# A change to a kernel

A Trainium2 kernel in raw Bass. Each change is traced through the code before it is run; then its result is given, and at the end why.

## The inputs

From the reference program:

~~~python
kernel_name = 'mk_gnn_ffn_d2_gnn_r8_ac5d8b'
~~~

The reference program's inputs, by name, type and shape:

~~~text
x: float32 [1250, 1024]
src: int32 [41250]
dst: int32 [41250]
edge_weight: float32 [41250]
L0_gnn_bias: float32 [1024]
L0_ffn_wg: float32 [1024, 8]
L0_ffn_w1: float32 [8, 1024, 512]
L0_ffn_b1: float32 [8, 512]
L0_ffn_w2: float32 [8, 512, 1024]
L0_ffn_b2: float32 [8, 1024]
L1_gnn_W: float32 [1024, 1024]
L1_gnn_b: float32 [1024]
L1_ffn_w1: float32 [4096, 1024]
L1_ffn_w2: float32 [1024, 4096]
~~~

## The kernel

This version passes the check below. Parts that the changes do not touch are left out, as marked.

~~~python
from contextlib import ExitStack
import concourse.bass as bass
from concourse import mybir
F32 = mybir.dt.float32
F16 = mybir.dt.float16
F8 = mybir.dt.float8e4
I32 = mybir.dt.int32
I16 = mybir.dt.int16
U32 = mybir.dt.uint32
ALU = mybir.AluOpType
ACT = mybir.ActivationFunctionType
AX = mybir.AxisListType
P = 128
N = 1250
D = 1024
NT = (N + P - 1) // P
LAST = N - (NT - 1) * P
NP = NT * P
KD = D // P
# ... lines 20 to 23 left out
WB = 8
# ... lines 25 to 31 left out
NE = 8
HID = 512
CAP = 2 * ((N + NE - 1) // NE)
SM = [P, P, CAP - 2 * P]
KH = HID // P
FH = 4096
KF = FH // P
SX = 1024.0
SW = 256.0
SH = 64.0
MAGIC = 12582912.0
LN_EPS = 1e-5
Q_EPS = 1e-5
class Steps:
    def __init__(self, eng, sem, base=0):
        self.eng, self.sem, self.base, self.n = eng, sem, base, 0
    def at(self, base):
        self.base, self.n = base, 0
    def inc(self, ins):
        ins.then_inc(self.sem, 1)
        self.n += 1
    def wait(self):
        self.eng.wait_ge(self.sem, self.base + self.n)
def build_kernel(nc, x_in, src_in, dst_in, ew_in, bias0_in, wg_in, w1_in, b1_in, w2_in, b2_in,
                 gw_in, gb_in, f1_in, f2_in, out):
    ctx = ExitStack()
    with ctx:
        OFF_X = (nc.sbuf_base + 31) // 32 * 32
        OFF_MISC = OFF_X + NT * D * 4
        OFF_AT = OFF_MISC + 14336
        OFF_LN = OFF_AT + NT * NP * 3
        OFF_BIG = OFF_LN + 26624
        END = nc.sbuf_usable_end // 32 * 32
        OFF_HS = END - 2 * NT * D * 2
# ... lines 66 to 68 left out
        def sb(area, name, shape, dt):
            n = 1
            for d in shape[1:]:
                n *= d
            size = (n * (2 if dt == F16 else 1 if dt == F8 else 4) + 31) // 32 * 32
            off = cur[area]
            cur[area] = off + size
            assert cur[area] <= lim[area], (area, name, cur[area] - lim[area])
            return nc.alloc_sbuf_tensor_at(name, shape, dt, offset=off)
        def restart(area, off):
            cur[area] = off
        def sem(name):
            return ctx.enter_context(nc.semaphore(name))
        x = sb("x", "x", [P, NT, D], F32)
        id16 = sb("misc", "id16", [P, P], F16)
        id32 = sb("misc", "id32", [P, P], F32)
        tri = sb("misc", "tri", [P, P], F16)
        ones16 = sb("misc", "ones16", [P, P], F16)
        ones32 = sb("misc", "ones32", [P, P], F32)
        bias_b = sb("misc", "bias_b", [P, D], F32)
        stats = sb("misc", "stats", [P, 2, 6], F32)
        mv_one = sb("misc", "mv_one", [P, 2], F32)
        mv = sb("misc", "mv", [P, NT, 2], F32)
        rstd = sb("misc", "rstd", [P, NT], F32)
        rtmp = sb("misc", "rtmp", [P, 2], F32)
        consts = sb("misc", "consts", [P, 4], F32)
        rounds_i = sb("misc", "rounds_i", [1, 2], I32)
        abs_acc = sb("misc", "abs_acc", [P, 32], F32)
        sw = sb("misc", "sw", [P, 8], F32)
        gates = sb("misc", "gates", [P, 2, NT], F32)
        slot_i = sb("misc", "slot_i", [P, 2 * NT], I32)
        tok_i = sb("misc", "tok_i", [P, 3 * NE], I32)
        b1c = sb("misc", "b1c", [P, NE, KH], F32)
        dinv = sb("misc", "dinv", [P, 3, NT], F32)
        fs = sb("misc", "fs", [P, 2, 16], F32)
        hm = sb("misc", "hm", [P, 2, 8], F32)
        wg32 = sb("misc", "wg32", [P, KD, NE], F32)
        wgs = sb("misc", "wgs", [P, KD, 2 * NE], F16)
        misc_mark = cur["misc"]
        w_at = sb("misc", "w_at", [P, 2, 2], F32)
        w_mid = sb("misc", "w_mid", [P, 2], F32)
        w_neg = sb("misc", "w_neg", [P, 2], F32)
        offs = sb("misc", "offs", [P, 4], F32)
        cur0 = sb("misc", "cur0", [P, 2], F32)
        start_f = sb("misc", "start_f", [P, 2], F32)
        nom = sb("misc", "nom", [P, 2], F32)
        far = sb("misc", "far", [P, 2], F32)
        pos = sb("misc", "pos", [P, 2], F32)
        idx_i = sb("misc", "idx_i", [P, 2], I32)
        zero = sb("misc", "zero", [P, 1], F32)
        flag = sb("misc", "flag", [P, 8], F32)
        flag16 = sb("misc", "flag16", [P, 2], F16)
        xn = sb("ln", "xn", [P, 2, D], F32)
        xh = sb("ln", "xh", [P, 2, D], F16)
        xl = sb("ln", "xl", [P, 2, D], F16)
        xth = sb("ln", "xth", [P, 2, KD, P], F16)
        xtl = sb("ln", "xtl", [P, 2, KD, P], F16)
        restart("ln", OFF_LN)
        st_c = sb("ln", "st_c", [P, NT, RING], F16)
        st_w = sb("ln", "st_w", [P, KD, RING], F32)
        pk = sb("ln", "pk", [P, 2, 4, CAPW], F16)
        seen = sb("ln", "seen", [P, 2, CAPW], F32)
        restart("ln", OFF_LN)
# ... lines 132 to 137 stand in the diff
        wt_l = sb("big", "wt_l", [P, KD, D], F16)
        abs_in = sb("big", "abs_in", [P, 2, 2048], F32)
        g_dst = sb("big", "g_dst", [P, 2, CAPW], I32)
        g_src = sb("big", "g_src", [P, 2, CAPW], I32)
        g_w = sb("big", "g_w", [P, 2, CAPW], F32)
        s_hi = sb("big", "s_hi", [P, CAPW], I32)
        s_lo = sb("big", "s_lo", [P, CAPW], I32)
        k_q = sb("big", "k_q", [P, CAPW], F32)
        k_v = sb("big", "k_v", [P, CAPW], F32)
        k_t = sb("big", "k_t", [P, CAPW], F32)
        k_z = sb("big", "k_z", [P, CAPW], F32)
        iota_f = sb("big", "iota_f", [P, CAPW], F32)
        tab = sb("big", "tab", [P, 2, 4, 2 * P], F16)
        iota_j = sb("big", "iota_j", [P, P, SLOTS], F16)
        big_mark = cur["big"]
        o_src = sb("big", "o_src", [P, 2, 2 * WB // SLOTS, P, SLOTS], F16)
        o_key = sb("big", "o_key", [P, 2, 2 * WB // SLOTS, 156, SLOTS], F16)
        restart("big", big_mark)
        nat_i = sb("big", "nat_i", [P, 3, P + 1], I32)
        nat_h = sb("big", "nat_h", [P, 3, P + 2], F16)
        nat_e = sb("big", "nat_e", [P, 3, 2], F32)
        thr = sb("big", "thr", [P, NTH], F16)
        under = sb("big", "under", [P, 3, NTH], F16)
        edge = sb("big", "edge", [P, 3, NTH], F16)
        lt = sb("big", "lt", [P, 4, P], F32)
        inv = sb("big", "inv", [P, 3, P], F16)
        restart("big", OFF_BIG)
        wstage = sb("big", "wstage", [P, 4, 2048], F32)
        w1h = sb("big", "w1h", [P, KD, HID], F16)
        w1l = sb("big", "w1l", [P, KD, HID], F16)
        w2h = sb("big", "w2h", [P, KH, D], F16)
        w2l = sb("big", "w2l", [P, KH, D], F16)
        xdh = sb("big", "xdh", [P, KD, CAP], F16)
        xdl = sb("big", "xdl", [P, KD, CAP], F16)
        hth = sb("big", "hth", [P, KH, CAP], F16)
        htl = sb("big", "htl", [P, KH, CAP], F16)
        ht32 = sb("big", "ht32", [P, 2, CAP], F32)
# ... lines 175 to 181 left out
        lmax = sb("ln", "lmax", [P, NT, 8], F32)
        lidx = sb("ln", "lidx", [P, NT, 8], U32)
        lidf = sb("ln", "lidf", [P, NT, 8], F32)
        mask = sb("ln", "mask", [P, 2, NT, NE], F16)
        tot_e = sb("ln", "tot_e", [P, NE, 2 * NT], F32)
        scan_o = sb("ln", "scan_o", [P, NE, 2 * NT], F32)
        loc3 = sb("ln", "loc3", [P, 2 * NT, NE], F32)
        rt = sb("ln", "rt", [P, 12, 2 * NT], F32)
        oh_lo = sb("ln", "oh_lo", [P, 2 * NT, P], F16)
        oh_hi = sb("ln", "oh_hi", [P, 2 * NT, 3 * NE], F16)
        oh_hi2 = sb("ln", "oh_hi2", [P, 2 * NT, 3 * NE], F16)
        restart("big", OFF_HS)
        xs_all = sb("big", "xs_all", [P, NT, 2 * D], F16)
        restart("big", OFF_BIG)
        gwt_h = sb("big", "gwt_h", [P, KD, D], F16)
        gwt_l = sb("big", "gwt_l", [P, KD, D], F16)
        h32 = sb("big", "h32", [P, D], F32)
        back_a = sb("big", "back_a", [P, 3, D], F32)
        restart("big", END - 4 * D)
        back_b = sb("big", "back_b", [P, D], F32)
        back = [back_a[:, 0, :], back_a[:, 1, :], back_a[:, 2, :], back_b[:, :]]
# ... lines 203 to 218 stand in the diff
        restart("wide", stage_mark)
        xn_f = sb("wide", "xn_f", [P, 2, D], F32)
        xq = sb("wide", "xq", [P, 2, D], F16)
        cur["late"] = OFF_AT
        hf = sb("late", "hf", [P, 2, FH], F32)
        restart("big", OFF_HS)
        hq = sb("big", "hq", [P, FH], F16)
        hqt = sb("big", "hqt", [P, KF, P], F16)
        out_t = sb("big", "out_t", [P, 2, D], F32)
        xqt = sb("big", "xqt", [P, 2, KD, P], F16)
        ps = ctx.enter_context(nc.psum_tensor("ps", [P, 8, 512], F32))
        def bank16(b):
            return ps[:, b, :].bitcast(F16)
# ... lines 232 to 270 left out
        s_abs = sem("s_abs")
# ... lines 272 to 293 left out
        s_wl = sem("s_wl")
        s_g = [sem(f"s_gx{i}") for i in range(3)]
        s_gth, s_gtl = sem("s_gth"), sem("s_gtl")
# ... lines 297 to 299 left out
        s_hh = sem("s_hh")
        s_hl = sem("s_hl")
        s_g2 = sem("s_g2")
# ... lines 303 to 308 stand in the diff
        s_gnh, s_gnl = sem("s_gnh"), sem("s_gnl")
        s_wtp = sem("s_wtp")
        s_wth, s_wtl = sem("s_wth"), sem("s_wtl")
        s_deg = sem("s_deg")
        s_degp = sem("s_degp")
        s_dinv = sem("s_dinv")
        s_dinv2 = sem("s_dinv2")
# ... lines 316 to 318 left out
        s_swp = sem("s_swp")
        s_swm = sem("s_swm")
# ... lines 321 to 344 left out
        def last_of(i, n, k=1):
            return isinstance(i, int) and i >= n - k
        def hold(eng):
            eng.sem_inc(s_held, 1)
        def pairs(eng, body, n=NT, peeled=2):
            if peeled < n:
                with eng.Fori(0, (n - peeled) // 2) as j:
                    for u in range(2):
                        body(2 * j + u, u)
            for i in range(n - peeled, n):
                body(i, i % 2)
        def ring(b):
            return slice(b * WB * WIN % RING, b * WB * WIN % RING + WB * WIN)
# ... lines 358 to 361 left out
        def piece(pos):
            return slice(4 + 2 * (pos % 2), 6 + 2 * (pos % 2))
        @block.sync
# ... lines 365 to 370 stand in the diff
                sp.dma_start(nat_i[:, a, :], bass.AP(tensor=dst_in.tensor, offset=dst_in.offset + a * P * P,
                                                     ap=[[P, P], [1, P + 1]])).then_inc(s_edges, 16)
            sp.wait_ge(s_pad, 1)
            n = ROWS - 1 - 2 * P
            sp.dma_start(nat_i[0:n, 2, :], bass.AP(tensor=dst_in.tensor, offset=dst_in.offset + 2 * P * P,
# ... lines 376 to 397 left out
            with sp.Fori(0, 8) as j:
                for u in range(2):
                    sp.wait_ge(s_abs, 2 * j + u + 1)
# ... lines 401 to 412 left out
                sp.wait_ge(s_xl, R_MOE + i + 1)
                sp.dma_start(rows_d[i], xs_all[:, i, :]).then_inc(s_xstore, 16)
            sp.wait_ge(s_toki, 1)
# ... lines 416 to 439 stand in the diff
            f2v = f2_in.rearrange("(j u p) (b d) -> b j u p d", p=P, u=4, b=4)
            with sp.Fori(0, KD) as j:
                for u in range(4):
# ... lines 443 to 450 left out
            def result(i, u):
                sp.wait_ge(s_f2r, i + 1)
                if last_of(i, NT):
                    sp.dma_start(out[(NT - 1) * P:N, :], out_t[0:LAST, u, :]).then_inc(s_out[u], 16)
                else:
                    sp.dma_start(res[i], out_t[:, u, :]).then_inc(s_out[u], 16)
# ... lines 457 to 462 stand in the diff
            g = nc.gpsimd
            ok = dict(allow_small_or_imprecise_dtypes=True)
            g.iota(thr[:, :], [[WIN, NTH]], base=0, channel_multiplier=0, **ok).then_inc(s_iota, 1)
# ... lines 466 to 468 left out
            g.memset(at_h[:, :, :].rearrange("p t c -> p (t c)").bitcast(F32), 0.0).then_inc(s_zero, 1)
            g.iota(iota_f[:, :], [[1, CAPW]], base=0, channel_multiplier=0, **ok).then_inc(s_iota, 1)
            g.memset(ones16[:, :], 1.0).then_inc(s_iota, 1)
# ... lines 472 to 485 left out
            for k, v in enumerate((LN_EPS, -0.5, SX, 1.0)):
                g.memset(consts[:, k:k + 1], v).then_inc(s_const, 1)
            g.memset(ones32[:, :], 1.0).then_inc(s_const, 1)
# ... lines 489 to 493 left out
            def rstd_tile(n, i, k):
                one = bass.ds(i, 1)
                pool.wait_ge(s_stat, n + 1)
                g.tensor_tensor(rtmp[:, 0:1], mv[:, one, 1], consts[:, 0:1], ALU.add).then_inc(s_pl, 1)
                pool.wait_ge(s_pl, 2 * n + 1)
                g.tensor_tensor(rtmp[:, 1:2], rtmp[:, 0:1], consts[:, 1:2], ALU.pow).then_inc(s_pl, 1)
                pool.wait_ge(s_pl, 2 * n + 2)
                g.tensor_tensor(rstd[:, one], rtmp[:, 1:2], consts[:, k:k + 1], ALU.mult).then_inc(s_rstd, 1)
# ... lines 502 to 512 left out
            def biased(i):
                pool.wait_ge(s_xn, R_GNN0 + i + 1)
                g.tensor_tensor(x[:, i, :], x[:, i, :], bias_b[:, :], ALU.add).then_inc(s_biased, 1)
# ... lines 516 to 536 left out
            for n in range(3 * NE):
                m = SM[n % 3]
                if n >= 3:
                    pool.wait_ge(s_gtl, n - 2)
# ... lines 541 to 548 stand in the diff
                    pool.wait_ge(s_mix, n - 3)
# ... lines 550 to 558 stand in the diff
            with pool.Fori(0, NT) as i:
                rstd_tile(3 * NT + i, i, 3)
        @block.tensor
        def _(pe):
            mm, tr = nc.tensor.matmul, nc.tensor.transpose
            pe.sem_inc(s_piece, 1)
            pe.sem_inc(s_mm, 1)
            pe.sem_inc(s_g2, 1)
            pe.sem_inc(s_wtp, 2)
            pe.sem_inc(s_ft, 2)
# ... lines 569 to 578 left out
            mm(ps[0:1, 7, 0:2], flag16[:, 0:1], ones16[:, 0:2], start=True, stop=True).then_inc(s_flagp, 1)
# ... lines 580 to 690 left out
            def logits_of(i, u):
# ... lines 692 to 695 left out
                for k in range(KD):
                    for a, lhs in enumerate((xth, xtl)):
                        last = mm(ps[:, 6 + u, 0:2 * NE], lhs[:, u, k, :], wgs[:, k, :],
# ... lines 699 to 703 left out
            mm(ps[:, 0, 0:2 * NT * NE], tri[:, :], masks, start=True, stop=True)
            mm(ps[:, 1, 0:2 * NT * NE], ones16[:, :], masks, start=True, stop=True).then_inc(s_cum, 1)
            pe.wait_ge(s_ohr, 1)
# ... lines 707 to 712 stand in the diff
                pe.wait_ge(s_g[s], 16 * e + 16)
                for part, (b, read, done) in enumerate(((4, s_gch, s_gth), (5, s_gcl, s_gtl))):
                    pe.wait_ge(read, n + 1)
                    hold(pe)
                    for k in range(KD):
# ... lines 718 to 723 stand in the diff
                pe.wait_ge(s_wl, 4 * e + 2)
                for hb in range(KH):
                    pe.wait_ge(s_g1r, 4 * e + hb + 1)
                    for k in range(KD):
                        for a, (lhs, rhs) in enumerate(((w1h, xdh), (w1h, xdl), (w1l, xdh))):
# ... lines 729 to 736 stand in the diff
                            gathered(e + 1, 2 * s + h)
                        pe.wait_ge(s_g2r, 6 * e + 2 * s + h + 1)
                        for k in range(KH):
                            if s == 0 and h == 0:
                                pe.wait_ge(s_hl, 2 + 4 * e + k + 1)
                                hold(pe)
                            for a, (lhs, rhs) in enumerate(((hth, w2h), (hth, w2l), (htl, w2h))):
                                last = mm(ps[0:m, (2 * s + h) % 3, :], lhs[:, k, s * P:s * P + m],
# ... lines 745 to 772 stand in the diff
            pe.wait_ge(s_hsh, NT)
            pe.wait_ge(s_hsl, 1 + NT)
            def weight_piece(n):
                pe.wait_ge(s_fq, 4 + n + 1)
                pe.wait_ge(s_fc, n + 1)
                for k in range(KD):
                    last = tr(bank16(4 + n % 4)[:, k * P:(k + 1) * P], fq[:, n % 2, k * P:(k + 1) * P], id16[:, :])
# ... lines 780 to 840 left out
        def _(act):
            cp = nc.scalar.activation
            act.sem_inc(s_bev, 2)
            act.sem_inc(s_absr, 2)
            act.sem_inc(s_abs, 2)
            act.sem_inc(s_gch, 1)
            act.sem_inc(s_g1r, 2)
            act.sem_inc(s_wth, 1)
            act.sem_inc(s_fc, 4)
            act.sem_inc(s_ge, 4)
            def packed(r, k):
                act.wait_ge(s_gat[k], 48 * r + 48)
                cp(pk[:, k, 2, :], g_w[:, k, :], ACT.Copy, scale=SW).then_inc(s_pka, 1)
                act.wait_ge(s_slo, 2 * r + k + 1)
                cp(pk[:, k, 1, :], s_lo[:, :], ACT.Copy).then_inc(s_pka, 1)
# ... lines 856 to 869 left out
            def abs_round(r, m):
                act.wait_ge(s_absinr[m % 2], 128 * r + 16 * (m // 2) + 16)
                cp(abs_in[:, m % 2, :], abs_in[:, m % 2, :], ACT.Abs, accum_out=abs_acc[:, m:m + 1]).then_inc(s_absr, 1)
            def abs_piece(m, u):
                act.wait_ge(s_absin[u], 8 * m - 8 * u + 16)
                hold(act)
                cp(abs_in[:, u, :], abs_in[:, u, :], ACT.Abs, accum_out=abs_acc[:, bass.ds(16 + m, 1)]).then_inc(s_abs, 1)
            def counts(r, t, part):
# ... lines 878 to 881 left out
                cp(at_h[:, t, first * P:past * P], flat[:, 0:(past - first) * P], ACT.Copy).then_inc(s_pa, 1)
            def weights(r, t):
                pos = place(t, 1)
                act.wait_ge(s_piece, 1 + PLACES * r + pos + 1)
                cp(wt_h[:, t, :], ps[:, piece(pos), :].rearrange("p b c -> p (b c)"), ACT.Copy).then_inc(s_pa, 1)
            act.wait_ge(s_nil, 1)
            for old in (wt_h, wt_l):
                cp(old[:, :, :].rearrange("p t d -> p (t d)").bitcast(F32), zero[:, 0:1].to_broadcast([P, KD * D // 2]),
                   ACT.Copy).then_inc(s_zero, 1)
            act.wait_ge(s_iota, 4)
            act.wait_ge(s_rows, 1)
            with act.Fori(0, act.value_load(rounds_i[0:1, 0:1], min_val=1, max_val=FINAL)) as r:
                act.wait_ge(s_idx, r + 1)
                for k in range(2):
                    cp(seen[:, k, :], iota_f[:, :], ACT.Square, bias=far[:, k:k + 1]).then_inc(s_sq, 1)
# ... lines 897 to 915 left out
            def high(n, u):
                act.wait_ge(s_xn, n + 1)
                cp(parts(n, u)[0], xn[:, u, :], ACT.Copy).then_inc(s_xh, 1)
            def copy_high(n, u):
                act.wait_ge(s_th, n + 1)
                cp(xth[:, u, :, :].rearrange("p k c -> p (k c)"), bank16(4), ACT.Copy).then_inc(s_xth, 1)
# ... lines 922 to 951 left out
            cp(rt[:, 1, 0:NT], rt[:, 0, 0:NT], ACT.Exp).then_inc(s_ex, 1)
            b1s = b1c[:, :, :].rearrange("p e h -> p (e h)")
            def split_high(e, q):
                act.wait_ge(s_wst[q], 16 * e + 16)
                w = w1h[:, 4 * q:4 * q + 4, :] if q < 2 else w2h[:, 2 * q - 4:2 * q - 2, :]
                cp(w.rearrange("p k h -> p (k h)"), wstage[:, q, :], ACT.Copy, scale=SW).then_inc(s_wh, 1)
            def gathered(e):
                for s in range(3):
                    m = SM[s]
# ... lines 961 to 967 stand in the diff
                    if hb == 0:
                        act.wait_ge(s_g2, 6 * e + 1)
                    cp(ht32[:, hb % 2, :], ps[:, 6 + hb % 2, 0:CAP], ACT.Relu, bias=b1s[:, bass.ds(4 * e + hb, 1)],
# ... lines 971 to 977 stand in the diff
                    act.wait_ge(s_g2, 1 + 6 * e + 6)
                    for q in range(2, 4):
                        split_high(e + 1, q)
# ... lines 981 to 983 left out
            act.wait_ge(s_xstore, 16 * NT)
            act.wait_ge(s_small, 2)
            gathered(0)
# ... lines 987 to 1004 stand in the diff
                cp(flat[:, bass.ds(i * D, D)], h32[:, :], ACT.Copy, scale=dinv[:, 1, bass.ds(i, 1)]).then_inc(s_hsh, 1)
            act.wait_ge(s_dinv2, 2)
            normalised(R_LIN1, h_high)
            act.wait_ge(s_mm, 1 + R_LIN1 + NT)
            act.wait_ge(s_hsl, 1 + NT)
            for n in range(64):
# ... lines 1011 to 1016 left out
                cp(part, bank16(4 + n % 4).rearrange("p (k c) -> p k c", k=KD), ACT.Copy, saturate=False).then_inc(s_fc, 1)
            def ffn_in(i, u):
                act.wait_ge(s_xqt, i + 1)
                cp(xqt[:, u, :, :].rearrange("p k c -> p (k c)"), bank16(6), ACT.Copy).then_inc(s_xqc, 1)
                act.wait_ge(s_hq, i + 1)
                for n in range(8):
                    act.wait_ge(s_f1, 8 * i + n + 1)
                    cp(hf[:, u, n * 512:(n + 1) * 512], ps[:, n % 4, :], ACT.Gelu, scale=fs[:, u, 3:4]).then_inc(s_ge, 1)
            def ffn_out(i):
                for q in range(4):
                    act.wait_ge(s_hqt, 4 * i + q + 1)
                    cp(hqt[:, 8 * q:8 * q + 8, :].rearrange("p k c -> p (k c)"), bank16(7 - q % 2), ACT.Copy).then_inc(s_hqc, 1)
# ... lines 1029 to 1040 left out
        def _(dve):
            v = nc.vector
            steps = Steps(dve, s_dv)
            def do(ins):
                steps.inc(ins)
                steps.wait()
            dve.sem_inc(s_batch, 1)
            dve.sem_inc(s_pd, 2)
            dve.sem_inc(s_mmread, 2)
            dve.sem_inc(s_gcl, 1)
            dve.sem_inc(s_hl, 2)
            dve.sem_inc(s_g2r, 3)
            dve.sem_inc(s_gnl, 2)
            dve.sem_inc(s_hsl, 1)
            dve.sem_inc(s_wtl, 1)
            dve.sem_inc(s_aggread, 2)
            dve.sem_inc(s_fq, 4)
            dve.sem_inc(s_hq, 2)
            v.memset(nat_i[:, 2, :], 2047).then_inc(s_pad, 1)
            v.memset(at_l[:, :, :].rearrange("p t c -> p (t c)").bitcast(F32), 0.0).then_inc(s_zero, 1)
# ... lines 1061 to 1070 left out
            steps.wait()
# ... lines 1072 to 1077 left out
            def first_edges(shift):
# ... lines 1079 to 1082 left out
                steps.wait()
# ... lines 1084 to 1099 left out
            v.tensor_scalar(rounds_i[0:1, 0:1], flag[0:1, 1:2], 1.0, None, ALU.add).then_inc(s_rows, 1)
            dve.wait_ge(s_rows, 1)
            def small_weights():
                dve.wait_ge(s_b1, 16)
                v.tensor_scalar(b1c[:, :, :], b1c[:, :, :], SH, None, ALU.mult).then_inc(s_small, 1)
# ... lines 1105 to 1107 left out
                v.tensor_tensor(wgs[:, :, NE:2 * NE], wg32[:, :, :], wgs[:, :, 0:NE], ALU.subtract).then_inc(s_small, 1)
# ... lines 1109 to 1129 left out
            def packed(r, k):
# ... lines 1131 to 1144 left out
                v.scalar_tensor_tensor(out=pk[:, k, 3, :], in0=g_w[:, k, :], scalar=SW, in1=pk[:, k, 2, :], op0=ALU.mult,
                                       op1=ALU.subtract).then_inc(s_pk, 1)
            def table(r, k):
                dve.wait_ge(s_piece, 1 + PLACES * r + k + 1)
                v.tensor_copy(tab[:, k, :, :].rearrange("p a (w c) -> p a w c", c=2),
                              bank16(piece(k).start).rearrange("p (a c w) -> p a w c", a=4, c=2)).then_inc(s_pd, 1)
# ... lines 1151 to 1158 left out
            def generate(r, b):
                u, k = b % 2, b // 16
                cols = slice(2 * WB * (b % 16), 2 * WB * (b % 16) + 2 * WB)
# ... lines 1162 to 1184 left out
            def weights_low(r, t):
                pos_ = place(t, 1)
                dve.wait_ge(s_pa, (PLACES - 2) * r + pos_ - 1)
                v.tensor_tensor(wt_l[:, t, :], ps[:, piece(pos_), :].rearrange("p b c -> p (b c)"), wt_h[:, t, :],
                                ALU.subtract).then_inc(s_pd, 1)
# ... lines 1190 to 1216 left out
            dve.sem_inc(s_built, 1)
# ... lines 1218 to 1220 left out
            def norm(r, i, u):
                if r == R_GNN0:
                    dve.wait_ge(s_rstd, i + 1 if isinstance(i, int) and i < 2 else 2 * i - 1)
# ... lines 1224 to 1227 left out
                v.tensor_scalar(xn[:, u, :], x[:, i, :], mv[:, i, 0:1], rstd[:, bass.ds(i, 1)], ALU.subtract, ALU.mult).then_inc(s_xn, 1)
            def low(n, u):
                dve.wait_ge(s_xh, n + 1)
                hi, lo = parts(n, u)
                v.tensor_tensor(lo, xn[:, u, :], hi, ALU.subtract).then_inc(s_xl, 1)
            def copy_low(n, u):
                dve.wait_ge(s_tl, n + 1)
                v.tensor_copy(xtl[:, u, :, :].rearrange("p k c -> p (k c)"), bank16(5)).then_inc(s_xtl, 1)
# ... lines 1236 to 1252 left out
            def gnn0(i, u):
                dve.wait_ge(s_biased, i + 1)
                dve.wait_ge(s_mm, 1 + R_GNN0 + i + 1)
                v.scalar_tensor_tensor(out=x[:, i, :], in0=pair_banks(u), scalar=1.0 / (SX * SW), in1=x[:, i, :],
                                       op0=ALU.mult, op1=ALU.add).then_inc(s_mmread, 1)
# ... lines 1258 to 1264 left out
            def logits_of(i, u):
                dve.wait_ge(s_mm, 1 + R_MOE + i + 1)
                v.tensor_reduce(logits[:, i, :], ps[:, 6 + u, 0:2 * NE].rearrange("p (a e) -> p e a", a=2), AX.X,
                                ALU.add).then_inc(s_mmread, 1)
# ... lines 1269 to 1293 left out
            steps.wait()
            for t in range(NT):
                steps.inc(v.max_index(lidx[:, t, :], lmax[:, t, :], logits[:, t, :]))
            v.tensor_tensor(rt[:, 0, 0:NT], lmax[:, :, 1], lmax[:, :, 0], ALU.subtract).then_inc(s_gd, 1)
            steps.wait()
# ... lines 1299 to 1303 left out
            steps.wait()
# ... lines 1305 to 1330 left out
            do(v.tensor_tensor(rt[:, 8, :], rt[:, 8, :], rt[:, 9, :], ALU.add))
            steps.inc(v.scalar_tensor_tensor(out=rt[:, 10, :], in0=rt[:, 8, :], scalar=-float(P), in1=rt[:, 2, :],
                                             op0=ALU.mult, op1=ALU.add))
            do(v.scalar_tensor_tensor(out=rt[:, 11, :], in0=rt[:, 5, :], scalar=3.0, in1=rt[:, 8, :],
                                      op0=ALU.mult, op1=ALU.add))
            do(v.scalar_tensor_tensor(out=rt[:, 9, :], in0=rt[:, 11, :], scalar=1.0, in1=rt[:, 4, :],
                                      op0=ALU.add, op1=ALU.mult))
            do(v.tensor_scalar(rt[:, 11, :], rt[:, 9, :], -1.0, None, ALU.add))
            steps.inc(v.tensor_tensor(oh_lo[:, :, :], iota_lo[:, :].unsqueeze(1).to_broadcast([P, 2 * NT, P]),
                                      rt[:, 10, :].unsqueeze(2).to_broadcast([P, 2 * NT, P]), ALU.is_equal))
            do(v.tensor_tensor(oh_hi[:, :, :], iota_lo[:, 0:3 * NE].unsqueeze(1).to_broadcast([P, 2 * NT, 3 * NE]),
# ... lines 1342 to 1347 stand in the diff
                dve.wait_ge(s_wh, 4 * e + q + 1)
                hi, lo = (w1h, w1l) if q < 2 else (w2h, w2l)
                part = slice(4 * q, 4 * q + 4) if q < 2 else slice(2 * q - 4, 2 * q - 2)
                flat = "p k h -> p (k h)"
                v.scalar_tensor_tensor(out=lo[:, part, :].rearrange(flat), in0=wstage[:, q, :], scalar=SW,
                                       in1=hi[:, part, :].rearrange(flat), op0=ALU.mult, op1=ALU.subtract).then_inc(s_wl, 1)
            def gathered(e, s):
                m = SM[s]
                dve.wait_ge(s_gtl, 3 * e + s + 1)
                v.tensor_copy(xdl[:, :, s * P:s * P + m],
                              bank16(5).rearrange("p (k c) -> p k c", k=KD)[:, :, 0:m]).then_inc(s_gcl, 1)
            def result_rows(e, ep, s, h):
# ... lines 1360 to 1370 stand in the diff
                more = not last_of(e, NE)
                if more:
                    gathered(e + 1, 0)
                    gathered(e + 1, 1)
                dve.wait_ge(s_b2, 16 * e + 16)
                result_rows(e, ep, 0, 0)
                if more:
                    gathered(e + 1, 2)
                result_rows(e, ep, 0, 1)
                if more:
                    split_low(e + 1, 0)
                result_rows(e, ep, 1, 0)
                result_rows(e, ep, 1, 1)
                if more:
                    split_low(e + 1, 1)
                result_rows(e, ep, 2, 0)
                result_rows(e, ep, 2, 1)
                if more:
                    for q in range(2, 4):
                        split_low(e + 1, q)
            dve.wait_ge(s_toki, 1)
# ... lines 1392 to 1414 stand in the diff
                    v.scalar_tensor_tensor(out=x[:, i, :], in0=back[2 * u + k], scalar=gates[:, k, bass.ds(i, 1)],
# ... lines 1416 to 1433 stand in the diff
            def lin1(i, u):
                if not last_of(i, NT, 3):
                    mixture(i + 3, 1 - u)
# ... lines 1437 to 1440 left out
                v.scalar_tensor_tensor(out=h32[:, :], in0=pair_banks(u), scalar=1.0 / (SX * SW), in1=bias_b[:, :],
                                       op0=ALU.mult, op1=ALU.add).then_inc(s_mmread, 1)
                dve.wait_ge(s_hsh, i + 1)
                v.scalar_tensor_tensor(out=hs_l[:, i, :], in0=h32[:, :], scalar=dinv[:, 1, bass.ds(i, 1)],
                                       in1=hs_h[:, i, :], op0=ALU.mult, op1=ALU.subtract).then_inc(s_hsl, 1)
            normalised(R_LIN1, lin1, peeled=4)
            def agg(i, u):
                dve.wait_ge(s_agg, i + 1)
                v.scalar_tensor_tensor(out=x[:, i, :], in0=pair_banks(u), scalar=dinv[:, 2, bass.ds(i, 1)], in1=x[:, i, :],
                                       op0=ALU.mult, op1=ALU.add).then_inc(s_aggread, 1)
# ... lines 1451 to 1459 left out
            def weight_piece(n):
# ... lines 1461 to 1465 left out
                v.scalar_tensor_tensor(out=fq[:, n % 2, :], in0=fnat[n % 4], scalar=sw[:, 4 + m:5 + m],
                                       in1=fneg[:, n % 2, :], op0=ALU.is_gt, op1=ALU.subtract).then_inc(s_fq, 1)
# ... lines 1468 to 1477 left out
            def quantise(i, u):
# ... lines 1479 to 1487 left out
                v.tensor_scalar(xq[:, u, :], xn_f[:, u, :], -MAGIC, 127.0, ALU.add, ALU.min).then_inc(s_xq, 1)
            def quantise_hidden(i, u):
# ... lines 1490 to 1502 left out
                v.tensor_scalar(hq[:, :], hf[:, u, :], -MAGIC, 127.0, ALU.add, ALU.min).then_inc(s_hq, 1)
            def result(i, u):
                dve.wait_ge(s_f2, i + 1)
                dve.wait_ge(s_out[u], 8 * i - 8 * u + 16)
                v.scalar_tensor_tensor(out=out_t[:, u, :], in0=ps[:, 4:6, :].rearrange("p b c -> p (b c)"),
                                       scalar=fs[:, u, 11:12], in1=x[:, i, :], op0=ALU.mult, op1=ALU.add).then_inc(s_f2r, 1)
# ... lines 1509 to 1543 left out
~~~

## The check

Each version is built for the chip and then run in the instruction-level simulator with its race detector on. The run must end, and the outputs must be finite and agree with the reference within bounds. A version can fail by a data race, a semaphore race, a deadlock, NaN or inf, wrong values, a read of memory that it has not written, or a refusal by the build. The simulator fills memory that was never written with NaN and refuses most reads of bytes that still belong to an earlier tile.

## Change 1, to the kernel above

~~~diff
--- before.py
+++ after.py
@@ -132,6 +132,9 @@
         gx = sb("ln", "gx", [P, 3, 2 * D], F16)
         eo = sb("ln", "eo", [P, 2, D], F32)
         b2b = sb("ln", "b2b", [P, D], F32)
+        restart("ln", OFF_LN)
+        gnat = sb("ln", "gnat", [P, 2, D], F32)
+        gnh = sb("ln", "gnh", [P, 2, D], F16)
         at_h = sb("at", "at_h", [P, NT, NP], F16)
         at_l = sb("at", "at_l", [P, NT, NP], F8)
         wt_h = sb("big", "wt_h", [P, KD, D], F16)
@@ -203,16 +206,14 @@
         restart("big", OFF_HS)
         hs_h = sb("big", "hs_h", [P, NT, D], F16)
         hs_l = sb("big", "hs_l", [P, NT, D], F16)
-        restart("big", OFF_HS)
-        gnat = sb("big", "gnat", [P, 2, D], F32)
-        gnh = sb("big", "gnh", [P, 2, D], F16)
-        gnl = sb("big", "gnl", [P, 2, D], F16)
         cur["wide"] = OFF_LN
         w1q = sb("wide", "w1q", [P, KD, FH], F8)
         w2q = sb("wide", "w2q", [P, KF, D], F8)
         stage_mark = cur["wide"]
         fnat_a = sb("wide", "fnat_a", [P, 3, D], F32)
         fnat = [fnat_a[:, 0, :], fnat_a[:, 1, :], fnat_a[:, 2, :], bias_b[:, :]]
+        restart("misc", misc_mark)
+        gnl = sb("misc", "gnl", [P, 2, D], F16)
         restart("misc", misc_mark)
         fq = sb("misc", "fq", [P, 2, D], F16)
         fneg = sb("misc", "fneg", [P, 2, D], F8)
@@ -303,6 +304,7 @@
         s_g2r = sem("s_g2r")
         s_b2 = sem("s_b2")
         s_eout = [sem("s_eout0"), sem("s_eout1")]
+        s_eoh = [sem("s_eoh0"), sem("s_eoh1")]
         s_back = [sem(f"s_back{i}") for i in range(4)]
         s_mix = sem("s_mix")
         s_gn = [sem("s_gn0"), sem("s_gn1")]
@@ -365,6 +367,7 @@
         def _(sp):
             for u in range(2):
                 sp.sem_inc(s_eout[u], 16)
+                sp.sem_inc(s_eoh[u], 16)
                 sp.sem_inc(s_out[u], 16)
             last_row = (ROWS - 1) * P
             for a in range(2):
@@ -416,24 +419,38 @@
             sp.wait_ge(s_xstore, 16 * NT)
             sp.dma_start(b2b[:, :], b2_in[0].partition_broadcast(P)).then_inc(s_b2, 16)
             expert_rows = eo_d.rearrange("(e s) d -> e s d", e=NE)
+            w1rows = gw_in.rearrange("(t p) d -> t p d", p=P)
+            def w1_rows(i):
+                if i < 2:
+                    sp.wait_ge(s_gtl, 3 * NE)
+                else:
+                    sp.wait_ge(s_gnl, 2 + i - 1)
+                sp.dma_start(gnat[:, i % 2, :], w1rows[i]).then_inc(s_gn[i % 2], 16)
             def expert(e, ep):
-                if not last_of(e, NE):
+                if last_of(e, NE):
+                    for i in range(2, KD - 1):
+                        w1_rows(i)
+                else:
                     for q in range(4):
                         sp.wait_ge(s_wl, 4 * e + q + 1)
                         expert_piece(e + 1, q)
                 for s in range(3):
                     u = (ep + s) % 2
                     sp.wait_ge(s_g2r, 3 + 6 * e + 2 * s + 2)
-                    sp.dma_start(expert_rows[e][s * P:s * P + SM[s], :], eo[0:SM[s], u, :]).then_inc(s_eout[u], 16)
+                    if s < 2:
+                        sp.dma_start(expert_rows[e][s * P:s * P + SM[s], :], eo[0:SM[s], u, :]).then_inc(s_eout[u], 16)
+                        if s == 0 and last_of(e, NE):
+                            w1_rows(KD - 1)
+                        if s == 1 and isinstance(e, int) and e == NE - 2:
+                            w1_rows(0)
+                            w1_rows(1)
+                    else:
+                        sp.dma_start(expert_rows[e][s * P:CAP, 0:512], eo[0:SM[s], u, 0:512]).then_inc(s_eout[u], 16)
+                        sp.dma_start(expert_rows[e][s * P:CAP, 512:D], eo[64:64 + SM[s], u, 512:D]).then_inc(s_eoh[u], 16)
                 if not last_of(e, NE):
                     sp.dma_start(b2b[:, :], b2_in[e + 1].partition_broadcast(P)).then_inc(s_b2, 16)
             pairs(sp, expert, NE)
             sp.dma_start(bias_b[:, :], gb_in.partition_broadcast(P)).then_inc(s_bias, 16)
-            w1rows = gw_in.rearrange("(t p) d -> t p d", p=P)
-            def w1_rows(i, u):
-                sp.wait_ge(s_gnl, i + 1)
-                sp.dma_start(gnat[:, u, :], w1rows[i]).then_inc(s_gn[u], 16)
-            pairs(sp, w1_rows, KD)
             sp.wait_ge(s_mix, 2 * NT)
             sp.wait_ge(s_mmread, 2 + R_LIN1 + NT)
             f1v = f1_in.rearrange("(j u p) d -> j u p d", p=P, u=4)
@@ -457,6 +474,7 @@
             pairs(sp, result)
             for u in range(2):
                 sp.wait_ge(s_eout[u], 16 + 16 * 3 * NE // 2)
+                sp.wait_ge(s_eoh[u], 16 + 16 * NE // 2)
                 sp.wait_ge(s_out[u], 16 + 16 * NT // 2)
         @block.gpsimd
         def _(pool):
@@ -541,8 +559,12 @@
                 pool.indirect_dma_start(out=gx[0:m, n % 3, :], out_offset=None, in_=xs_d[:, :],
                                         in_offset=bass.IndirectOffsetOnAxis(ap=tok_i[0:m, n:n + 1], axis=0)
                                         ).then_inc(s_g[n % 3], 16)
+                if n == 2:
+                    pool.wait_ge(s_degp, 1)
+                    g.tensor_tensor(dinv[:, 0, :], dinv[:, 1, :], consts[:, 1:2].to_broadcast([P, NT]), ALU.pow).then_inc(s_dinv, 1)
             for u in range(2):
                 pool.wait_ge(s_eout[u], 16 + 16 * 3 * NE // 2)
+                pool.wait_ge(s_eoh[u], 16 + 16 * NE // 2)
             for n in range(2 * NT):
                 col = (n % 2) * NT + n // 2
                 if n >= 4:
@@ -550,9 +572,6 @@
                 pool.indirect_dma_start(out=back[n % 4], out_offset=None, in_=eo_d[:, :],
                                         in_offset=bass.IndirectOffsetOnAxis(ap=slot_i[:, col:col + 1], axis=0)
                                         ).then_inc(s_back[n % 4], 16)
-                if n == 3:
-                    pool.wait_ge(s_degp, 1)
-                    g.tensor_tensor(dinv[:, 0, :], dinv[:, 1, :], consts[:, 1:2].to_broadcast([P, NT]), ALU.pow).then_inc(s_dinv, 1)
                 if n % 2 == 1 and n >= 3:
                     rstd_tile(2 * NT + n // 2 - 1, n // 2 - 1, 2)
             rstd_tile(3 * NT - 1, NT - 1, 2)
@@ -707,6 +726,14 @@
             for n in range(2 * NT):
                 last = mm(ps[:, 2, 0:3 * NE], oh_lo[:, n, :], oh_hi2[:, n, :], start=(n == 0), stop=(n == 2 * NT - 1))
             last.then_inc(s_tok, 1)
+            for i in range(NT):
+                for b in range(NT):
+                    for a, t in enumerate((at_h, at_l)):
+                        last = mm(ps[:, 3, i:i + 1], t[:, b, i * P:(i + 1) * P], ones16[:, 0:1],
+                                  start=(b == 0 and a == 0), stop=(b == NT - 1 and a == 1))
+            last.then_inc(s_deg, 1)
+            pe.wait_ge(s_swp, 1)
+            mm(ps[:, 3, 16:18], ones32[:, :], sw[:, 0:2], start=True, stop=True).then_inc(s_swm, 1)
             pe.wait_ge(s_toki, 1)
             def gathered(e, s):
                 m, n = SM[s], 3 * e + s
@@ -718,6 +745,17 @@
                         c = part * D + k * P
                         last = tr(bank16(b)[:, k * P:k * P + m], gx[0:m, s, c:c + P], id16[0:m, 0:m])
                     last.then_inc(done, 1)
+            def w1_t(i):
+                u = i % 2
+                pe.wait_ge(s_gnh, i + 1)
+                pe.wait_ge(s_wth, i + 1)
+                for k in range(KD):
+                    tr(bank16(4)[:, k * P:(k + 1) * P], gnh[:, u, k * P:(k + 1) * P], id16[:, :])
+                pe.wait_ge(s_gnl, 2 + i + 1)
+                pe.wait_ge(s_wtl, i + 1)
+                for k in range(KD):
+                    last = tr(bank16(5)[:, k * P:(k + 1) * P], gnl[:, u, k * P:(k + 1) * P], id16[:, :])
+                last.then_inc(s_wtp, 1)
             def expert(e, ep):
                 pe.wait_ge(s_gch, 1 + 3 * e + 3)
                 pe.wait_ge(s_gcl, 1 + 3 * e + 3)
@@ -729,8 +767,10 @@
                             last = mm(ps[:, 6 + hb % 2, 0:CAP], lhs[:, k, hb * P:(hb + 1) * P], rhs[:, k, :],
                                       start=(k == 0 and a == 0), stop=(k == KD - 1 and a == 2))
                     last.then_inc(s_g1, 1)
+                    if last_of(e, NE) and hb >= 1:
+                        w1_t(hb - 1)
                 pe.wait_ge(s_wl, 4 * e + 4)
-                for s in range(3):
+                for s in range(2):
                     m = SM[s]
                     for h in range(2):
                         if not last_of(e, NE) and 2 * s + h < 3:
@@ -745,28 +785,22 @@
                                           rhs[:, k, h * 512:(h + 1) * 512],
                                           start=(k == 0 and a == 0), stop=(k == KH - 1 and a == 2))
                         last.then_inc(s_g2, 1)
+                        if last_of(e, NE):
+                            w1_t(3 + 2 * s + h)
+                m = SM[2]
+                pe.wait_ge(s_g2r, 6 * e + 6)
+                for k in range(KH):
+                    for a, (lhs, rhs) in enumerate(((hth, w2h), (hth, w2l), (htl, w2h))):
+                        for h in range(2):
+                            last = mm(ps[64 * h:64 * h + m, 1 + h, :], lhs[:, k, 2 * P:2 * P + m],
+                                      rhs[:, k, h * 512:(h + 1) * 512],
+                                      start=(k == 0 and a == 0), stop=(k == KH - 1 and a == 2))
+                last.then_inc(s_g2, 2)
+                if last_of(e, NE):
+                    w1_t(KD - 1)
             for s in range(3):
                 gathered(0, s)
             pairs(pe, expert, NE)
-            def w1_t(i, u):
-                pe.wait_ge(s_gnh, i + 1)
-                pe.wait_ge(s_wth, i + 1)
-                for k in range(KD):
-                    tr(bank16(4)[:, k * P:(k + 1) * P], gnh[:, u, k * P:(k + 1) * P], id16[:, :])
-                pe.wait_ge(s_gnl, 2 + i + 1)
-                pe.wait_ge(s_wtl, i + 1)
-                for k in range(KD):
-                    last = tr(bank16(5)[:, k * P:(k + 1) * P], gnl[:, u, k * P:(k + 1) * P], id16[:, :])
-                last.then_inc(s_wtp, 1)
-            pairs(pe, w1_t, KD)
-            for i in range(NT):
-                for b in range(NT):
-                    for a, t in enumerate((at_h, at_l)):
-                        last = mm(ps[:, 6, i:i + 1], t[:, b, i * P:(i + 1) * P], ones16[:, 0:1],
-                                  start=(b == 0 and a == 0), stop=(b == NT - 1 and a == 1))
-            last.then_inc(s_deg, 1)
-            pe.wait_ge(s_swp, 1)
-            mm(ps[:, 7, 0:2], ones32[:, :], sw[:, 0:2], start=True, stop=True).then_inc(s_swm, 1)
             pe.wait_ge(s_wth, 1 + KD)
             pe.wait_ge(s_wtl, 1 + KD)
             normalised(R_LIN1, lambda i, u: product(R_LIN1 + i, u, gwt_h, gwt_l))
@@ -961,7 +995,18 @@
                     act.wait_ge(s_gth, 3 * e + s + 1)
                     cp(xdh[:, :, s * P:s * P + m], bank16(4).rearrange("p (k c) -> p k c", k=KD)[:, :, 0:m],
                        ACT.Copy).then_inc(s_gch, 1)
+            def w1_high(i):
+                u = i % 2
+                act.wait_ge(s_gn[u], 16 * (i // 2) + 16)
+                act.wait_ge(s_wtp, i + 1)
+                cp(gnh[:, u, :], gnat[:, u, :], ACT.Copy, scale=SW).then_inc(s_gnh, 1)
+            def w1_part(i):
+                act.wait_ge(s_wl, 4 * NE)
+                act.wait_ge(s_wtp, 2 + i + 1)
+                cp(gwt_h[:, :, i * P:(i + 1) * P], bank16(4).rearrange("p (k c) -> p k c", k=KD), ACT.Copy).then_inc(s_wth, 1)
             def expert(e, ep):
+                if last_of(e, NE):
+                    w1_high(0)
                 for hb in range(KH):
                     act.wait_ge(s_g1, 4 * e + hb + 1)
                     act.wait_ge(s_hl, 4 * e + hb + 1)
@@ -971,7 +1016,14 @@
                        scale=SH / (SX * SW)).then_inc(s_g1r, 1)
                     act.wait_ge(s_g1r, 2 + 4 * e + hb + 1)
                     cp(hth[:, hb, :], ht32[:, hb % 2, :], ACT.Copy).then_inc(s_hh, 1)
-                if not last_of(e, NE):
+                    if last_of(e, NE):
+                        w1_high(hb + 1) if hb < 2 else w1_part(hb - 2)
+                if last_of(e, NE):
+                    for i in range(3, KD):
+                        w1_high(i)
+                        w1_part(i - 1)
+                    w1_part(KD - 1)
+                else:
                     gathered(e + 1)
                     for q in range(2):
                         split_high(e + 1, q)
@@ -987,18 +1039,6 @@
             for q in range(2, 4):
                 split_high(0, q)
             pairs(act, expert, NE)
-            act.wait_ge(s_g2, 1 + 6 * NE)
-            def w1_high(i, u):
-                act.wait_ge(s_gn[u], 8 * i - 8 * u + 16)
-                act.wait_ge(s_wtp, i + 1)
-                cp(gnh[:, u, :], gnat[:, u, :], ACT.Copy, scale=SW).then_inc(s_gnh, 1)
-            w1_high(0, 0)
-            def w1_part(i, u):
-                if not last_of(i, KD):
-                    w1_high(i + 1, 1 - u)
-                act.wait_ge(s_wtp, 2 + i + 1)
-                cp(gwt_h[:, :, bass.ds(i * P, P)], bank16(4).rearrange("p (k c) -> p k c", k=KD), ACT.Copy).then_inc(s_wth, 1)
-            pairs(act, w1_part, KD)
             def h_high(i, u):
                 act.wait_ge(s_mmread, 2 + R_LIN1 + i + 1)
                 flat = hs_h[:, :, :].rearrange("p t d -> p (t d)")
@@ -1342,6 +1382,8 @@
                                rt[:, 11, :].unsqueeze(2).to_broadcast([P, 2 * NT, 3 * NE]), ALU.is_equal))
             v.tensor_tensor(oh_hi2[:, :, :], oh_hi[:, :, :], tok_f[:, :].unsqueeze(2).to_broadcast([P, 2 * NT, 3 * NE]),
                             ALU.mult).then_inc(s_ohr, 1)
+            dve.wait_ge(s_abs, 2 + 16)
+            v.tensor_reduce(sw[:, 0:2], abs_acc[:, :].rearrange("p (m n) -> p m n", m=2), AX.X, ALU.add).then_inc(s_swp, 1)
             dve.wait_ge(s_tok, 1)
             v.tensor_copy(tok_i[:, :], ps[:, 2, 0:3 * NE]).then_inc(s_toki, 1)
             def split_low(e, q):
@@ -1360,11 +1402,42 @@
                 m, u = SM[s], (ep + s) % 2
                 if h == 0:
                     dve.wait_ge(s_eout[u], 24 * e + 8 * s - 8 * u + 16)
+                if h == 0 and s == 1:
+                    dve.wait_ge(s_eoh[u], 16 + 8 * e + 8 * ep)
                 dve.wait_ge(s_g2, 1 + 6 * e + 2 * s + h + 1)
                 cols = slice(h * 512, (h + 1) * 512)
-                v.scalar_tensor_tensor(out=eo[0:m, u, cols], in0=ps[0:m, (2 * s + h) % 3, :], scalar=1.0 / (SH * SW),
-                                       in1=b2b[0:m, cols], op0=ALU.mult, op1=ALU.add).then_inc(s_g2r, 1)
+                rows = slice(64 * h, 64 * h + m) if s == 2 else slice(0, m)
+                v.scalar_tensor_tensor(out=eo[rows, u, cols], in0=ps[rows, (2 * s + h) % 3, :], scalar=1.0 / (SH * SW),
+                                       in1=b2b[rows, cols], op0=ALU.mult, op1=ALU.add).then_inc(s_g2r, 1)
+            def w1_low(i):
+                u = i % 2
+                dve.wait_ge(s_gnh, i + 1)
+                dve.wait_ge(s_wtp, i + 1)
+                v.scalar_tensor_tensor(out=gnl[:, u, :], in0=gnat[:, u, :], scalar=SW, in1=gnh[:, u, :],
+                                       op0=ALU.mult, op1=ALU.subtract).then_inc(s_gnl, 1)
+            def w1_part(i):
+                dve.wait_ge(s_wtp, 2 + i + 1)
+                v.tensor_copy(gwt_l[:, :, i * P:(i + 1) * P], bank16(5).rearrange("p (k c) -> p k c", k=KD)).then_inc(s_wtl, 1)
+            def last_expert(e, ep):
+                w1_low(0)
+                for hb in range(KH):
+                    dve.wait_ge(s_hh, 4 * e + hb + 1)
+                    v.tensor_tensor(htl[:, hb, :], ht32[:, hb % 2, :], hth[:, hb, :], ALU.subtract).then_inc(s_hl, 1)
+                    w1_low(hb + 1) if hb < 2 else w1_part(hb - 2)
+                dve.wait_ge(s_b2, 16 * e + 16)
+                for n in range(4):
+                    w1_low(3 + n)
+                    w1_part(2 + n)
+                    result_rows(e, ep, n // 2, n % 2)
+                w1_low(KD - 1)
+                result_rows(e, ep, 2, 0)
+                result_rows(e, ep, 2, 1)
+                w1_part(KD - 2)
+                w1_part(KD - 1)
             def expert(e, ep):
+                if last_of(e, NE):
+                    last_expert(e, ep)
+                    return
                 for hb in range(KH):
                     dve.wait_ge(s_hh, 4 * e + hb + 1)
                     v.tensor_tensor(htl[:, hb, :], ht32[:, hb % 2, :], hth[:, hb, :], ALU.subtract).then_inc(s_hl, 1)
@@ -1392,23 +1465,21 @@
             dve.wait_ge(s_xstore, 16 * NT)
             for q in range(2):
                 split_low(0, q)
+            dve.wait_ge(s_deg, 1)
+            v.tensor_scalar(dinv[:, 1, :], ps[:, 3, 0:NT], 1.0, None, ALU.add).then_inc(s_degp, 1)
+            dve.wait_ge(s_dinv, 1)
+            v.tensor_scalar(dinv[:, 1, :], dinv[:, 0, :], SH, None, ALU.mult).then_inc(s_dinv2, 1)
+            v.tensor_scalar(dinv[:, 2, :], dinv[:, 0, :], 1.0 / SH, None, ALU.mult).then_inc(s_dinv2, 1)
+            dve.wait_ge(s_dinv2, 2)
+            dve.wait_ge(s_swm, 1)
+            do(v.tensor_scalar(sw[:, 2:4], ps[:, 3, 16:18], 1.0 / (D * FH), Q_EPS, ALU.mult, ALU.max))
+            steps.inc(v.tensor_scalar(sw[:, 4:6], sw[:, 2:4], 0.5, None, ALU.mult))
+            do(v.tensor_scalar(sw[:, 6:8], sw[:, 2:4], -0.5, None, ALU.mult))
             for s in range(3):
                 gathered(0, s)
             for q in range(2, 4):
                 split_low(0, q)
             pairs(dve, expert, NE)
-            def w1_low(i, u):
-                dve.wait_ge(s_gnh, i + 1)
-                dve.wait_ge(s_wtp, i + 1)
-                v.scalar_tensor_tensor(out=gnl[:, u, :], in0=gnat[:, u, :], scalar=SW, in1=gnh[:, u, :],
-                                       op0=ALU.mult, op1=ALU.subtract).then_inc(s_gnl, 1)
-            w1_low(0, 0)
-            def w1_part(i, u):
-                if not last_of(i, KD):
-                    w1_low(i + 1, 1 - u)
-                dve.wait_ge(s_wtp, 2 + i + 1)
-                v.tensor_copy(gwt_l[:, :, bass.ds(i * P, P)], bank16(5).rearrange("p (k c) -> p k c", k=KD)).then_inc(s_wtl, 1)
-            pairs(dve, w1_part, KD)
             def mixture(i, u):
                 for k in range(2):
                     dve.wait_ge(s_back[2 * u + k], 8 * i - 8 * u + 16)
@@ -1416,18 +1487,6 @@
                                            in1=x[:, i, :], op0=ALU.mult, op1=ALU.add).then_inc(s_mix, 1)
                     dve.wait_ge(s_mix, 2 * i + k + 1)
                 statistics(2 * NT + i, i)
-            dve.wait_ge(s_deg, 1)
-            v.tensor_scalar(dinv[:, 1, :], ps[:, 6, 0:NT], 1.0, None, ALU.add).then_inc(s_degp, 1)
-            dve.wait_ge(s_dinv, 1)
-            v.tensor_scalar(dinv[:, 1, :], dinv[:, 0, :], SH, None, ALU.mult).then_inc(s_dinv2, 1)
-            v.tensor_scalar(dinv[:, 2, :], dinv[:, 0, :], 1.0 / SH, None, ALU.mult).then_inc(s_dinv2, 1)
-            dve.wait_ge(s_dinv2, 2)
-            dve.wait_ge(s_abs, 2 + 16)
-            v.tensor_reduce(sw[:, 0:2], abs_acc[:, :].rearrange("p (m n) -> p m n", m=2), AX.X, ALU.add).then_inc(s_swp, 1)
-            dve.wait_ge(s_swm, 1)
-            do(v.tensor_scalar(sw[:, 2:4], ps[:, 7, 0:2], 1.0 / (D * FH), Q_EPS, ALU.mult, ALU.max))
-            steps.inc(v.tensor_scalar(sw[:, 4:6], sw[:, 2:4], 0.5, None, ALU.mult))
-            do(v.tensor_scalar(sw[:, 6:8], sw[:, 2:4], -0.5, None, ALU.mult))
             dve.wait_ge(s_bias, 32)
             for i in range(3):
                 mixture(i, i % 2)
~~~

### Trace

1. The hunks, in order.
- SBUF: `gnat`, `gnh` move to `OFF_LN`, over `gx`; `gnl` moves to `misc_mark`.
- New semaphores `s_eoh[0..1]`, preset to 16.
- SP: `w1_rows` goes inside experts 6 and 7; the `s = 2` store splits on `s_eout` and `s_eoh`; final `s_eoh` wait.
- Pool: the `dinv` power moves to gather `n == 2`; `s_eoh` wait.
- PE: degree and `sw` matmuls move ahead of the experts, from banks 6 and 7 into bank 3; `w1_t` (banks 4, 5) goes inside expert 7; `s = 2` writes banks 1 and 2, incrementing `s_g2` by 2.
- ACT: `w1_high`, `w1_part` go inside expert 7; `act.wait_ge(s_g2, 1 + 6 * NE)` is removed.
- DVE: the `sw` reduce and `dinv` block move early; `result_rows` gains a row offset; `last_expert` is new.

2. Is `gx` overwritten while in use? `gx` is 3·2048·2 = 12288 bytes. `gnat` (8192) plus `gnh` (4096) is 12288, ending where `eo` starts. Rows 0 and 1 wait `s_gtl >= 24`, the last gather transpose. The Trainium skill (PSUM — Partial Sum Buffer) states that matmuls complete in program order, so all reads of `gx` are over. `gnh` follows through `s_gn`.

3. `gnl` is 4096 bytes where `fq` and `fneg` take 6144. Its first write follows `s_gnh >= 1`, after the edge phase that used the small tiles there. DVE sees `s_wtp >= 10` before any `fq` write.

4. With the `s_g2` wait gone, is `wstage` still read when `gwt_h`/`gwt_l` (16384 bytes each, over its 32768) are written? ACT waits `s_wl >= 32`. DVE `w1_part(0)` follows `s_hh >= 31`; ACT produced that after `s_hl >= 31`, which is DVE's `htl` of `hb = 0`, issued behind `split_low(7, 3)` on an in-order queue. Both halves are covered.

5. Banks 4 and 5. PE enters expert 7 with `s_gch, s_gcl >= 25`, all gather copies read. `w1_t(i)` waits `s_wth, s_wtl >= i + 1` (preset 1): i = 0 is free, i = 4 needs part 3, i = 7 needs part 6. Readers wait `s_wtp >= 2 + i + 1`. `w1_rows(i)` waits `s_gnl >= i + 1`, which is `w1_low(i - 2)`, itself behind `w1_high(i - 2)`.

6. Can expert 7 lock up?
- `w1_t(0)`, after `hb = 1`, needs `w1_high(0)` and `w1_low(0)`, first on their engines; row 0 was loaded in expert 6.
- `w1_t(1)`, after `hb = 2`, needs both `w1_part(0)`, placed after `hb = 2` work already produced.
- `w1_high(2)` needs `s_wtp >= 3` and row 2 (`s_gnl >= 3`), both from step 0.
- Row 6 needs `w1_low(4)`, behind `result_rows(7, 1, 0, 0)`, whose `s_eout` and `s_b2` come from expert 6's DMAs.
- Row 7 needs `s_g2r >= 47` and `w1_low(5)`, which needs only `w1_t(3)`.
- `w1_t(6)` needs `w1_low(6)` and part 5, both ahead of `result_rows(…, 1, 1)`. `w1_low(7)` needs `s_wtp >= 8`.
No cycle appears.

7. The paired `s = 2` matmuls. `CAP` = 314, `m` = 58; outputs are `ps[0:58, 1]` and `ps[64:122, 2]`, each group with its own `start` in its own bank. `pe.wait_ge(s_g2r, 6 * e + 6)` is 3 + 6e + 3: pieces 0, 1, 2 are read, freeing banks 1 and 2. `s_g2` jumps from 6e + 5 to 6e + 7 in one increment, meeting the waits at 6e + 6 and 6e + 7; the total of six per expert is unchanged. `b2b` is broadcast to all partitions, and `eo`, `ps`, `b2b` share `rows`.

8. `s_eoh` counts. The `s = 2` slot is `ep`; its next writer is expert e + 1 at `s = 1`. e = 0: `u` = 1, wait 16, the preset. e = 1: `u` = 0, wait 32, expert 0's store. e = 2: `u` = 1, wait 32, expert 1's. e = 7: `u` = 0, wait 80, stores of 0, 2, 4, 6. The final wait is 16 + 64 = 80. The two stores cover columns 0:512 and 512:1024 of 58 rows, all written.

9. Early blocks. Pool waits `s_degp` after three gathers; DVE raises it after `split_low(0, 0..1)` and `s_deg`, needing no later gather. The ACT lines that call `abs_piece` are left out, so `s_abs >= 18` at the new place is not decided here. Earlier users of bank 3 are left out too.

10. Bank 3 now has two uses. PE:
`last.then_inc(s_deg, 1)`
`pe.wait_ge(s_swp, 1)`
`mm(ps[:, 3, 16:18], ones32[:, :], sw[:, 0:2], ...).then_inc(s_swm, 1)`
DVE:
`dve.wait_ge(s_deg, 1)`
`v.tensor_scalar(dinv[:, 1, :], ps[:, 3, 0:NT], ...)`
and only later `dve.wait_ge(s_swm, 1)`.
Does anything order the read of columns 0:10 against the write of 16:18?
- Read first: PE's only wait there is `s_swp`, raised by a DVE instruction issued before the read. PE does not wait on `s_degp`.
- Write first: DVE's earlier waits are `s_tok`, `s_toki`, `s_xstore`, `s_wh` 1 and 2, and `s_deg`. `s_tok` and `s_deg` come from earlier matmuls. After ACT's `gathered(0)` only `split_high(0, 2..3)` is printed, so `s_wh` 1 and 2 precede that PE-dependent point. DVE's own `gathered(0, s)` comes after the read.
The same `s_deg` completion releases the DVE read while the `sw` matmul is next on PE. Both span all 128 partitions. The Trainium skill (PSUM — Partial Sum Buffer) states that a TensorE write and a VectorE read on one bank and quadrant collide even at disjoint columns. The old code held these results in banks 6 and 7. The two accesses are unordered.

11. The `start=True` of that matmul clears bits, not data, and the ten degree groups are finished by then, so it spoils no sum.

12. Weighing. Aliases, counts and the interleaving in expert 7 close on printed lines. The missing order on bank 3 holds on every schedule and lies before expert 0, ahead of the other changed code. The open point on `s_abs` rests on unprinted lines and ranks lower. The forecast is a PSUM bank conflict between the `sw` matmul and the degree read.

Verdict before the run: it fails with a data race (chance of passing: 20 in 100).

### Result

The version failed with a data race.

~~~text
PsumBankConflict: PSUM bank conflict (core 0): DVE READ(ps) and the earlier PE WRITE(ps) both use PSUM bank 3, partitions 0-31, and nothing orders them: the earlier instruction is PE instruction #2252 and engine DVE is only synchronized with PE instructions through #2251.
Prior Instruction I-3534 :  PE Matmult wait:S[s_swp]>=1 out=[dt.float32@ps_set+1552:[[4096, 128], [1, 2]]] in=[dt.float32@sw_64_set:[[8, 128], [1, 2]], dt.float32@ones32_54_set:[[128, 128], [1, 128]]] start_tensor_calc=True stop_tensor_calc=True tile_size=(128, 128) tile_position=(0, 0)  update:S[s_swm]++1
Current Instruction I-9507 : DVE TensorScalarPtr wait:S[s_deg]>=1 out=[dt.float32@dinv_69_set+10:[[30, 128], [1, 10]]] in=[dt.float32@ps_set+1536:[[4096, 128], [1, 10]], 1] op0=AluOpType.add reverse0=False op1=AluOpType.bypass reverse1=False apply_transpose=False is_tensor_scalar_addr=False is_scalar_tensor_tensor=False is_tensor_tensor_scan=False negate_second_output=False  update:S[s_degp]++1
~~~

## Trying a fix

Step 10 found this. PE #2252 is the `s_swm` matmul writing bank 3 columns 16:18; DVE is synchronized only through #2251, the last degree matmul, while reading 0:10. The repair can hold PE until the read completes; `s_degp` signals exactly that and needs no new bank.

~~~diff
--- before.py
+++ after.py
@@ -734,4 +734,5 @@
             last.then_inc(s_deg, 1)
             pe.wait_ge(s_swp, 1)
+            pe.wait_ge(s_degp, 1)
             mm(ps[:, 3, 16:18], ones32[:, :], sw[:, 0:2], start=True, stop=True).then_inc(s_swm, 1)
             pe.wait_ge(s_toki, 1)
~~~

The matmul now follows the degree read, whose own increment releases it. DVE reaches that read needing `s_tok`, `s_deg`, stores and `s_wh` pieces 1 and 2, likely none dependent on later PE work, so no lock-up is expected. Counts and allocations stay unchanged. The remaining risk is a second fault in expert 7 or the paired matmuls that the early stop hid; their printed waits and slot counts close. Chance of passing: 82 in 100.

The patched version passed the check.

The run confirms that with `pe.wait_ge(s_degp, 1)` the kernel ends without a reported fault; it was not run on a chip. This cures the fault. It also adds an order: `gathered(0, s)` on PE now also stands behind DVE's `split_low(0, 0..1)` and degree read. Moving `dve.wait_ge(s_swm, 1)` above that read would also order the pair. The forecast's list omits DVE's `s_abs` and `s_toki` waits; its "likely" rests on left-out ACT lines.

## Why change 1 failed

The rule is in the Trainium skill (PSUM — Partial Sum Buffer): two engines on one bank and quadrant collide even at disjoint columns, so the guard goes by bank and quadrant, not by address. Before the change these results lay in banks 6 and 7, so the `sw` matmul and the degree read never shared a bank.

On a chip, an overlap in time would raise `PSUM_COLLISION` and could corrupt the degrees read (not run).

The trace in hindsight. Step 10 decided it, and it holds: it named both instructions, the missing order in each direction, and the old banks 6 and 7. Its list of DVE's earlier waits leaves out `dve.wait_ge(s_abs, 2 + 16)`. That wait cannot order the pair: the `sw` matmul waits for `s_swp`, which DVE raises only after it.

One clause of step 6 is false as written: `w1_low(5)` does not need only `w1_t(3)`; it also waits `s_gnh >= 6`, which is `w1_high(5)`, and stands behind `result_rows(7, 1, 0, 1)` on DVE. No cycle follows from that.

Step 9 left `s_abs >= 18` and earlier users of bank 3 open because the lines are left out. The patched version keeps both placements and passes, which settles them for the simulator. It also keeps the aliases, the `s_eoh` counts and the expert 7 interleaving of steps 2 to 8, though no run tested these hunks alone. Step 10's placing of `s_wh` 1 and 2 before ACT's `gathered(0)` was inferred around left-out lines; the patched version relies on it, since PE now waits for a read behind those pieces, and it did not lock up. Step 3's "after the edge phase" also rested partly on unprinted lines.

To carry over. When a change packs two matmul results into one PSUM bank, check that every VectorE or ScalarE access to that bank and quadrant is ordered against every matmul that writes there: waits must put each matmul either wholly before the access or wholly after it. Disjoint columns give no protection.
